# Vision-transformer layer: patch embedding, causal attention, routed expert feed-forward

A Trainium2 kernel in raw Bass, and a series of changes to it. Each change is traced through the code, then its result is given.

The kernel embeds 592 tokens in five tiles of 128, normalises them, runs causal 16-head attention in 16 units, and sends each token to one of eight experts, with conditional tiles for experts that receive more than 128 tokens. The tensor engine accumulates in the eight banks of one PSUM tensor `ps`; the scalar and vector engines empty those banks, and GPSIMD computes the powers and issues the gathers and scatters. Expert weights and gathered rows pass through rings of four slots, while `xt`, `gt`, `ysum` and `yout` have two halves each. Every engine runs its own instruction queue, and counting semaphores order the queues: a producer raises a semaphore, most of them named in `q`, and a consumer waits for a running total. Each PSUM bank serves several phases, so a wait on the last reader stands before a bank's next writer.

## The inputs

The reference program's inputs, by name, type and shape:

~~~text
x: float32 [16, 96, 96, 3]
cls_tok: float32 [1, 1, 256]
L0_tok_W_proj: float32 [256, 768]
L0_tok_b_proj: float32 [256]
L0_tok_pos_emb: float32 [36, 256]
L0_attn_W_qkv: float32 [256, 768]
L0_attn_b_qkv: float32 [768]
L0_attn_W_out: float32 [256, 256]
L0_attn_b_out: float32 [256]
L0_ffn_w_red: float32 [256, 16]
L0_ffn_wg: float32 [8, 16]
L0_ffn_w1: float32 [8, 256, 1024]
L0_ffn_b1: float32 [8, 1024]
L0_ffn_w2: float32 [8, 1024, 256]
L0_ffn_b2: float32 [8, 256]
~~~

## The kernel

This version passes the check below. Parts that the changes do not touch are left out, as marked.

~~~python
from contextlib import ExitStack
import numpy as np
import concourse.bass as bass
from concourse import mybir
ALU = mybir.AluOpType
ACT = mybir.ActivationFunctionType
F32 = mybir.dt.float32
BF16 = mybir.dt.bfloat16
U32 = mybir.dt.uint32
I32 = mybir.dt.int32
AX = mybir.AxisListType
B, PATCHES, D, HEADS, DH = 16, 36, 256, 16, 16
S = PATCHES + 1
T = B * S
P = 128
NT = -(-T // P)
TP = NT * P
TAIL = T - (NT - 1) * P
PD = 768
KE = PD // P
KD = D // P
HH = HEADS // KD
HS = HH * S
PAIRS = B // 2
UNITS = PAIRS * KD
ROW_B = 64
ROWS = ROW_B + S
GH = 3
CH = -(-HH // GH)
GS = GH * S
VW = DH + 1
VI = HEADS * VW
E, F = 8, 1024
FT = F // P
SLOTS = E * P
OVF = (T + E * (P - 1)) // P - E
RING = 4
EPS = 1e-5
FAR = 4096.0
NOROW = 1024
_F = {}
_at = 0
for _name, _n in (("ident", P), ("kmask", HH), ("vmask", 2 * HEADS), ("revidx", E), ("keyoff", NT),
                  ("valid", NT), ("thr", OVF), ("tri", E * E), ("tilenum", OVF), ("pow", 2),
                  ("iota", SLOTS)):
    _F[_name] = (_at, _at + _n)
    _at += _n
NF = _at
_B = {}
_at = 0
for _name, _n in (("ident", ROW_B), ("causal", HS), ("ones", P), ("before", P), ("token", 3 * NT)):
    _B[_name] = (_at, _at + _n)
    _at += _n
NB = _at
PROJ_AT = {2 * (-(-min(P * (j + 1), T) // (2 * S)) - 1) + 1 + 4: j for j in range(NT)}
STEPS = max(PROJ_AT) + 4
def constants():
    cf = np.zeros((P, NF), np.float32)
    p = np.arange(P)
    def put(name, v):
        a, b = _F[name]
        cf[:, a:b] = v
    put("ident", np.eye(P))
    put("kmask", p[:, None] // DH == np.arange(HH)[None])
    h = np.arange(2 * HEADS) % HH
    put("vmask", p[:, None] // S == (h % GH)[None])
    put("revidx", E - np.arange(E)[None])
    tok = p[:, None] + P * np.arange(NT)[None]
    put("keyoff", E * P + FAR * (tok >= T))
    put("valid", tok < T)
    put("thr", P * (1 + np.arange(OVF))[None])
    put("tri", (np.arange(E)[:, None] >= np.arange(E)[None]).reshape(1, -1))
    put("tilenum", np.arange(OVF)[None])
    put("pow", np.array([[-0.5, 0.5]]))
    put("iota", np.arange(SLOTS)[None])
    cb = np.zeros((P, NB), np.float32)
    def putb(name, v):
        a, b = _B[name]
        cb[:, a:b] = v
    putb("ident", np.eye(P)[:, :ROW_B])
    causal = np.where(np.arange(S)[None] <= p[:, None], 0.0, -1e30)
    putb("causal", np.tile(causal, (1, HH)))
    putb("ones", 1.0)
    putb("before", p[:, None] < p[None])
    putb("token", np.stack([tok // 8, tok % 8, np.ones_like(tok)], -1).reshape(P, -1))
    sel = np.zeros((S + 1, TP), np.float32)
    t = np.arange(T)
    sel[t % S, t] = 1.0
    sel[S, t] = t % S > 0
    return cf, cb.astype(np.dtype("bfloat16")), sel
def vit_tower(nc, embed_in, table, w_qkv, b_qk, b_v, w_out, b_out, wg, w_red_t, w1, b1, w2, b2,
              cf_d, cb_d, sel_d, out):
    ctx = ExitStack()
    with ctx:
        def sb(name, shape, dt=F32):
            return ctx.enter_context(nc.sbuf_tensor(name, shape, dt))
        def sem(name):
            return ctx.enter_context(nc.semaphore(name))
        hz_d = nc.dram_tensor("hz_scratch", [TP, 2 * D], F32, kind="Internal").ap()
        cf = sb("cf", [P, NF])
        cb = sb("cb", [P, NB], BF16)
        def C(name):
            a, b = _F[name]
            return cf[:, a:b]
        def CB(name):
            a, b = _B[name]
            return cb[:, a:b]
        ident = C("ident")
        sel = sb("sel", [S + 1, TP])
        tab = sb("tab", [S + 1, D])
        wqkv = sb("wqkv", [P, KD, 3 * D])
        wout = sb("wout", [P, KD, D])
        bqk = sb("bqk", [P, 2 * KD])
# ... lines 114 to 126 left out
        G = sb("G", [P, KD, E])
# ... lines 128 to 174 left out
        NTILE = E + OVF
# ... lines 176 to 194 left out
        def late(n):
            at[0] += n
            return early[:, at[0] - n:at[0]]
        rows = late(RING * 2 * D).rearrange("p (r n) -> p r n", r=RING)
        gt = late(2 * FT * P).rearrange("p (b f n) -> p b f n", b=2, f=FT)
# ... lines 200 to 205 left out
        ps = ctx.enter_context(nc.psum_tensor("ps", [P, 8, 512], F32))
        BS, BP, BO, BV, BZ = 0, 2, 4, 6, 7
        cum = ps[:, 5, 64:64 + NT * E].rearrange("p (j e) -> p j e", e=E)
        cntp = ps[:, 5, 112:112 + E]
        lgp = [ps[:, bank, 320:320 + NT * E].rearrange("p (j e) -> p j e", e=E) for bank in (BZ, BV)]
        EARLY = 2
        infp = ps[:, 4, 128:128 + 6 * (E + OVF)].rearrange("p (t c) -> p t c", c=6)
        names = """loaded_sel loaded_tab loaded_cf loaded_cb loaded_wqkv loaded_wout loaded_bqk
            loaded_bv loaded_bout loaded_b1 loaded_b2 loaded_wg loaded_wred
            embedded h_saved veps_ready rstd_ready xn_ready xnt_ps xnt_ready thrice_ready
            wg_sq wg_norm wgn_ready wgnt_ps wgnt_ready g_ps g_ready bqs_ready
            qk_ps k_ready q_ready kbd_dve kbd_act v_zeroed v_ps v_ready pads_ready
            scores_ps shifted_ready probs_ready probst_ps probst_ready o_ps o_ready ot_ps ot_ready
            hb_ready proj_ps veps2_ready rstd2_ready h2_ready z_ready zt_ps zt_ready logits_ps
            hz_stored hot_ready low_ready elow_ready cum_ps info_ready place_ready info_ps slots_ready
            xt_ps xt_ready hidden_ps gelu_ready y_ps y_ready
            meta_ready oplace_ready oinfo_ps oslots_ready
            dve_chain""".split()
        q = {n: sem(n) for n in names}
        loaded_emb = [sem(f"loaded_emb{k}") for k in range(KE)]
        loaded_w = [sem(f"loaded_w{r}") for r in range(RING)]
        scattered = [sem(f"scattered{b}") for b in range(2)]
        gathered = [sem(f"gathered{r}") for r in range(RING)]
        block = ctx.enter_context(nc.Block())
        def used_columns(ap):
            return ap.rearrange("p (a s) -> p a s", a=2)[:, :, 0:S]
        def tile_of(t):
            b1t = b1s[:, t, :] if t < E else b1o[:, t - E, :]
            b2t = b2s[:, t, :] if t < E else b2o[:, t - E, :]
            return t % RING, b1t, b2t
        @block.sync
        def _(sp):
            for k in range(KE):
                sp.dma_start(emb[:, k, :], embed_in[k]).then_inc(loaded_emb[k], 16)
            sp.dma_start(wqkv[:, :, :], w_qkv.rearrange("(k p) n -> p k n", p=P)).then_inc(q["loaded_wqkv"], 16)
            sp.dma_start(wout[:, :, :], w_out.rearrange("(k p) n -> p k n", p=P)).then_inc(q["loaded_wout"], 16)
            def load_expert(t):
                r = t % RING
                if t >= RING:
                    sp.wait_ge(q["y_ps"], t - RING + 1)
                sp.dma_start(w1s[:, r, :, :], w1[t].rearrange("(k p) f -> p k f", p=P)).then_inc(loaded_w[r], 16)
                sp.dma_start(w2s[:, r, :, :], w2[t].rearrange("(k p) d -> p k d", p=P)).then_inc(loaded_w[r], 16)
            for t in range(RING - 1):
                load_expert(t)
            for j in range(NT):
                if j == 2:
                    sp.wait_ge(q["v_ps"], PAIRS)
                    load_expert(RING - 1)
                sp.wait_ge(q["z_ready"], j + 1)
                sp.dma_start(hz_d[j * P:(j + 1) * P, :], hz[:, j, :]).then_inc(q["hz_stored"], 16)
            for t in range(RING, E):
                load_expert(t)
            sp.wait_ge(q["meta_ready"], 1)
            n = sp.value_load(meta[0:1, OVF:OVF + 1], min_val=0, max_val=OVF)
            for i in range(OVF):
                with sp.If(n > i):
                    e = sp.value_load(meta[0:1, i:i + 1], min_val=0, max_val=E - 1)
                    r = (E + i) % RING
                    sp.wait_ge(q["y_ps"], E + i - RING + 1)
                    sp.dma_start(w1s[:, r, :, :],
                                 w1[bass.ds(e, 1)].rearrange("o (k p) f -> p (o k) f", p=P)).then_inc(loaded_w[r], 16)
                    sp.dma_start(w2s[:, r, :, :],
                                 w2[bass.ds(e, 1)].rearrange("o (k p) d -> p (o k) d", p=P)).then_inc(loaded_w[r], 16)
                    sp.dma_start(b1o[:, i, :],
                                 b1[bass.ds(e, 1)].rearrange("o p f -> p (o f)")).then_inc(loaded_w[r], 16)
                    sp.dma_start(b2o[:, i, :], b2[bass.ds(e, 1)].partition_broadcast(P).rearrange("p o d -> p (o d)"))\
                      .then_inc(loaded_w[r], 16)
            for b in range(2):
                sp.wait_ge(scattered[b], 16 * E // 2)
        @block.scalar
        def _(act):
            act.dma_start(sel[:, :], sel_d).then_inc(q["loaded_sel"], 16)
            act.dma_start(tab[:, :], table).then_inc(q["loaded_tab"], 16)
            act.dma_start(cf[:, :], cf_d).then_inc(q["loaded_cf"], 16)
            act.dma_start(wgs[:, :], wg).then_inc(q["loaded_wg"], 16)
            act.dma_start(wredt[:, :], w_red_t).then_inc(q["loaded_wred"], 16)
            act.dma_start(cb[:, :], cb_d).then_inc(q["loaded_cb"], 16)
            act.dma_start(bqk[:, :], b_qk).then_inc(q["loaded_bqk"], 16)
            act.dma_start(bv[:, :], b_v).then_inc(q["loaded_bv"], 16)
            act.dma_start(bout[:, :], b_out.partition_broadcast(P)).then_inc(q["loaded_bout"], 16)
            act.dma_start(b1s[:, :, :], b1.rearrange("e p f -> p e f")).then_inc(q["loaded_b1"], 16)
            act.dma_start(b2s[:, :, :], b2.partition_broadcast(P)).then_inc(q["loaded_b2"], 16)
            for j in range(NT):
                act.wait_ge(q["embedded"], j + 1)
                nc.scalar.activation(h[:, j, :], ps[:, j, 0:D], ACT.Copy).then_inc(q["h_saved"], 1)
            for j in range(NT):
                act.wait_ge(q["xnt_ps"], j + 1)
                nc.scalar.activation(xnt[:, :, j * P:(j + 1) * P],
                                     ps[:, 5 + 2 * (j % 2), 0:KD * P].rearrange("p (k n) -> p k n", k=KD),
                                     ACT.Copy).then_inc(q["xnt_ready"], 1)
            act.wait_ge(q["xnt_ready"], NT)
            for k in range(KD):
                nc.scalar.activation(thrice[k].rearrange("p (b r s) -> p b r s", r=GH, s=S),
                                     xnt[:, k, 0:T].rearrange("p (b s) -> p b s", s=S).unsqueeze(2)
                                     .to_broadcast([P, B, GH, S]), ACT.Copy).then_inc(q["thrice_ready"], 1)
            act.wait_ge(q["bqs_ready"], 1)
            act.wait_ge(q["pads_ready"], 1)
            for c in range(KD):
                act.wait_ge(q["qk_ps"], KD + c + 1)
                nc.scalar.activation(qt[:, c, 0:T].rearrange("p (a n) -> p a n", a=2),
                                     ps[:, 2 + 2 * c:4 + 2 * c, 0:T // 2],
# ... lines 307 to 314 left out
            for i in range(STEPS):
# ... lines 316 to 334 left out
                if i - 2 in PROJ_AT:
# ... lines 336 to 339 left out
                    nc.scalar.activation(zt[:, j % 2, :, :],
                                         ps[:, BZ, 0:KD * P].rearrange("p (k n) -> p k n", k=KD),
                                         ACT.Copy).then_inc(q["zt_ready"], 1)
            act.wait_ge(q["low_ready"], 1)
            nc.scalar.activation(elow[:, :, :], low[:, :, :], ACT.Exp).then_inc(q["elow_ready"], 1)
            act.wait_ge(q["loaded_b1"], 16)
            def gelu(t):
                b1t = tile_of(t)[1]
                if t >= 2:
                    act.wait_ge(q["y_ps"], t - 1)
                for f in range(FT):
                    if f % 4 == 0:
                        act.wait_ge(q["hidden_ps"], 2 * t + f // 4 + 1)
                    nc.scalar.activation(gt[:, t % 2, f, :],
                                         ps[:, 2 * (t % 2) + f // 4, (f % 4) * P:(f % 4 + 1) * P],
                                         ACT.Gelu, bias=b1t[:, f:f + 1]).then_inc(q["gelu_ready"], 1)
            for t in range(E):
                gelu(t)
            act.wait_ge(q["meta_ready"], 1)
            n = act.value_load(meta[0:1, OVF:OVF + 1], min_val=0, max_val=OVF)
            for i in range(OVF):
                with act.If(n > i):
                    act.wait_ge(loaded_w[i % RING], 32 * 2 + 64)
                    gelu(E + i)
        @block.tensor
        def _(pe):
            pe.wait_ge(q["wgn_ready"], 1)
            nc.tensor.transpose(ps[0:16, BZ, 0:E], wgn[:, :], ident[0:E, 0:E]).then_inc(q["wgnt_ps"], 1)
            pe.wait_ge(q["wgnt_ready"], 1)
            pe.wait_ge(q["loaded_wred"], 16)
            for k in range(KD):
                m = nc.tensor.matmul(ps[:, BZ, 16 + k * E:16 + (k + 1) * E], wredt[:, k * P:(k + 1) * P], wgnt[:, :],
                                     start=True, stop=True)
            m.then_inc(q["g_ps"], 1)
            pe.wait_ge(q["g_ready"], 1)
            pe.wait_ge(q["loaded_sel"], 16)
            pe.wait_ge(q["loaded_tab"], 16)
            for j in range(NT):
                nc.tensor.matmul(ps[:, j, 0:D], sel[:, j * P:(j + 1) * P], tab[:, :], start=True, stop=False)
            def embed(k, j):
                return nc.tensor.matmul(ps[:, j, 0:D], emb[:, k, j * P:(j + 1) * P], emb[:, k, TP:TP + D],
                                        start=False, stop=(k == KE - 1))
            for k in range(KE - 3):
                pe.wait_ge(loaded_emb[k], 16)
                for j in range(NT):
                    embed(k, j)
            for k in range(KE - 3, KE):
                pe.wait_ge(loaded_emb[k], 16)
            for j in range(NT):
                for k in range(KE - 3, KE):
                    m = embed(k, j)
                m.then_inc(q["embedded"], 1)
            def turn_normalised(j):
                pe.wait_ge(q["xn_ready"], j + 1)
                if j >= 2:
                    pe.wait_ge(q["xnt_ready"], j - 1)
                for k in range(KD):
                    m = nc.tensor.transpose(ps[:, 5 + 2 * (j % 2), k * P:(k + 1) * P], xn[:, j, k * P:(k + 1) * P], ident)
                m.then_inc(q["xnt_ps"], 1)
            HALF = T // 2
            for j in range(-(-HALF // P)):
                turn_normalised(j)
            pe.wait_ge(q["loaded_wqkv"], 16)
            pe.wait_ge(q["h_saved"], NT)
            pe.wait_ge(q["g_ready"], 1)
            pe.wait_ge(q["xnt_ready"], -(-HALF // P))
            for a in range(2):
                for n, (col, bank) in enumerate(((D, 0), (D + P, 6), (0, 2), (P, 4))):
                    for k in range(KD):
                        m = nc.tensor.matmul(ps[:, bank + a, 0:HALF], wqkv[:, k, col:col + P],
                                             xnt[:, k, a * HALF:(a + 1) * HALF], start=(k == 0), stop=(k == KD - 1))
                    if a:
                        m.then_inc(q["qk_ps"], 1)
                if a == 0:
                    for j in range(-(-HALF // P), NT):
                        turn_normalised(j)
                    pe.wait_ge(q["xnt_ready"], NT)
            def values(pair):
                if pair >= 1:
                    pe.wait_ge(q["v_ready"], pair)
                else:
                    pe.wait_ge(q["k_ready"], 2)
                    pe.wait_ge(q["thrice_ready"], KD)
                for a in range(2):
                    t0 = (2 * pair + a) * GS
                    for k in range(KD):
                        lhs = thrice[k][:, t0:t0 + GS]
                        m = nc.tensor.matmul(ps[0:GS, BV, a * D:(a + 1) * D], lhs, wqkv[:, k, 2 * D:3 * D],
                                             start=(k == 0), stop=(k == KD - 1))
                m.then_inc(q["v_ps"], 1)
            def scores(u):
                pair, c = u // 2, u % 2
                bank = BS + u % 2
                if u < 2:
                    pe.wait_ge(q["q_ready"], u + 1)
# ... lines 435 to 439 left out
                for a, w in ((0, ROW_B), (1, S)):
                    t0 = (2 * pair + a) * S
                    nc.tensor.matmul(ps[a * ROW_B:a * ROW_B + w, bank, 0:HS], qt[:, c, t0:t0 + w],
                                     kbd[:, c, 2 * pair + a, :, :].rearrange("p h s -> p (h s)"), start=True, stop=False)
                for a, w in ((0, ROW_B), (1, S)):
                    m = nc.tensor.matmul(ps[a * ROW_B:a * ROW_B + w, bank, 0:HS], CB("ident")[0:S, 0:w],
                                         CB("causal")[0:S, :], start=False, stop=True)
                m.then_inc(q["scores_ps"], 1)
            def transposed(u):
                pe.wait_ge(q["probs_ready"], u + 1)
                if u >= 2:
                    pe.wait_ge(q["probst_ready"], u - 1)
                for g in range(CH):
                    m = nc.tensor.transpose(ps[0:GS, BP + u % 2, g * ROWS:(g + 1) * ROWS],
                                            probs[:, u % 2, g * GS:(g + 1) * GS], ident[0:ROWS, 0:ROWS])
                m.then_inc(q["probst_ps"], 1)
# ... lines 456 to 468 left out
            def turned(u):
                pe.wait_ge(q["o_ready"], u + 1)
                nc.tensor.transpose(ps[:, BO + u % 2, 320:320 + ROWS], o[:, u % 2, :], ident[0:ROWS, 0:ROWS])\
                    .then_inc(q["ot_ps"], 1)
# ... lines 473 to 523 left out
            def slot_info(t, c):
                for j in range(NT):
                    m = nc.tensor.matmul(infp[:, t, :], place[:, j, c:c + P], info[:, j, :],
                                         start=(j == 0), stop=(j == NT - 1))
                return m
            pe.wait_ge(q["info_ready"], 1)
            for part, (t0, t1) in enumerate(((0, 2), (2, E))):
# ... lines 531 to 533 left out
                m.then_inc(q["info_ps"], 1)
            def turn_rows(t):
                pe.wait_ge(gathered[t % RING], 16 * (t // RING + 1))
                if t >= 2:
                    pe.wait_ge(q["xt_ready"], t - 1)
                for k in range(KD):
                    m = nc.tensor.transpose(ps[:, 6 + t % 2, k * P:(k + 1) * P],
                                            rows[:, t % RING, D + k * P:D + (k + 1) * P], ident)
                m.then_inc(q["xt_ps"], 1)
            def hidden(t):
                r = t % RING
                pe.wait_ge(loaded_w[r], 32 * (t // RING + 1) + (32 if t >= E else 0))
                pe.wait_ge(q["xt_ready"], t + 1)
                if t >= 2:
                    pe.wait_ge(q["gelu_ready"], FT * (t - 1))
                for f in range(FT):
                    for k in range(KD):
                        m = nc.tensor.matmul(ps[:, 2 * (t % 2) + f // 4, (f % 4) * P:(f % 4 + 1) * P],
                                             w1s[:, r, k, f * P:(f + 1) * P], xt[:, t % 2, k, :],
                                             start=(k == 0), stop=(k == KD - 1))
                    if f % 4 == 3:
                        m.then_inc(q["hidden_ps"], 1)
            def down(t):
                r = t % RING
                if t >= 2:
                    pe.wait_ge(q["y_ready"], t - 1)
                for f in range(FT):
                    pe.wait_ge(q["gelu_ready"], FT * t + f + 1)
                    m = nc.tensor.matmul(ps[:, 4 + t % 2, 0:D], gt[:, t % 2, f, :], w2s[:, r, f, :],
                                         start=(f == 0), stop=(f == FT - 1))
                m.then_inc(q["y_ps"], 1)
            turn_rows(0)
            hidden(0)
            turn_rows(1)
            for t in range(1, E):
                hidden(t)
                if t + 1 < E:
                    turn_rows(t + 1)
                down(t - 1)
            down(E - 1)
            pe.wait_ge(q["meta_ready"], 1)
            n = pe.value_load(meta[0:1, OVF:OVF + 1], min_val=0, max_val=OVF)
            with pe.If(n > 0):
                pe.wait_ge(q["oplace_ready"], 1)
                pe.wait_ge(q["y_ready"], E - 1)
                for i in range(OVF):
                    m = slot_info(E + i, i * P)
                m.then_inc(q["oinfo_ps"], 1)
            for i in range(OVF):
                with pe.If(n > i):
                    turn_rows(E + i)
                    hidden(E + i)
                    down(E + i)
        @block.vector
        def _(dve):
            chain = [0]
            def link(ins):
                chain[0] += 1
                ins.then_inc(q["dve_chain"], 1)
                dve.wait_ge(q["dve_chain"], chain[0])
            V = nc.vector
# ... lines 595 to 599 left out
            link(V.reciprocal(wgv[:, 3:4], wgv[:, 2:3]))
            V.tensor_scalar(wgn[:, :], wgs[:, :], wgv[:, 3:4], None, ALU.mult).then_inc(q["wgn_ready"], 1)
            dve.wait_ge(q["loaded_bqk"], 16)
            V.tensor_scalar(bqs[:, :], bqk[:, 0:KD], DH ** -0.5, None, ALU.mult).then_inc(q["bqs_ready"], 1)
            def norm_stats(src, st, m, ve, j, signal):
                link(V.bn_stats(st[:, j, :], src))
                link(V.bn_aggr(m[:, j, :], st[:, j, :]))
                V.tensor_scalar(ve[:, j:j + 1], m[:, j, 1:2], EPS, None, ALU.add).then_inc(signal, 1)
            def norm_apply(dst, src, m, rs, j):
                return V.tensor_scalar(dst, src, m[:, j, 0:1], rs[:, j:j + 1], ALU.subtract, ALU.mult)
            dve.wait_ge(q["wgnt_ps"], 1)
            V.tensor_copy(wgnt[:, :], ps[0:16, BZ, 0:E]).then_inc(q["wgnt_ready"], 1)
            dve.wait_ge(q["g_ps"], 1)
            V.tensor_copy(G[:, :, :], ps[:, BZ, 16:16 + KD * E].rearrange("p (k e) -> p k e", e=E))\
                .then_inc(q["g_ready"], 1)
            for j in range(NT + 1):
                if j < NT:
                    dve.wait_ge(q["h_saved"], j + 1)
                    norm_stats(h[:, j, :], stats, mv, veps, j, q["veps_ready"])
                if j:
                    dve.wait_ge(q["rstd_ready"], j)
                    norm_apply(xn[:, j - 1, :], h[:, j - 1, :], mv, rstd, j - 1).then_inc(q["xn_ready"], 1)
            for c in range(KD):
                dve.wait_ge(q["qk_ps"], c + 1)
                V.tensor_scalar(kt[:, c, :].rearrange("p (a n) -> p a n", a=2), ps[:, 6 * c:6 * c + 2, 0:T // 2],
                                bqk[:, KD + c:KD + c + 1], None, ALU.add).then_inc(q["k_ready"], 1)
                dve.wait_ge(q["k_ready"], c + 1)
                for hd in range(HH if c == 0 else 5):
                    V.tensor_scalar(kbd[:, c, :, hd, :], kt[:, c, :].rearrange("p (b s) -> p b s", s=S),
                                    C("kmask")[:, hd:hd + 1], None, ALU.mult).then_inc(q["kbd_dve"], 1)
            def values(pair):
                if pair == 0:
                    dve.wait_ge(q["v_zeroed"], 2)
                dve.wait_ge(q["v_ps"], pair + 1)
                V.tensor_tensor(
                    vbd[:, 2 * pair * VI:2 * (pair + 1) * VI].rearrange("p (h w) -> p h w", w=VW)[:, :, 0:DH],
                    ps[0:GS, BV, :].rearrange("p (h w) -> p h w", w=DH),
                    C("vmask")[0:GS, :].unsqueeze(2).to_broadcast([GS, 2 * HEADS, DH]), ALU.mult).then_inc(q["v_ready"], 1)
            values(0)
            for i in range(STEPS):
                if i < UNITS:
                    s3 = ps[0:ROWS, BS + i % 2, 0:HS].rearrange("p (h s) -> p h s", s=S)
                    dve.wait_ge(q["scores_ps"], i + 1)
                    link(V.tensor_reduce(negmax[:, i % 2, :], s3, AX.X, ALU.max, negate=True))
                    if i >= 2:
                        dve.wait_ge(q["probs_ready"], i - 1)
# ... lines 646 to 664 left out
                if i in PROJ_AT:
                    j = PROJ_AT[i]
                    dve.wait_ge(q["proj_ps"], j + 1)
                    dve.wait_ge(q["hb_ready"], j + 1)
                    V.tensor_tensor(hz[:, j, 0:D], ps[:, BZ, 0:D], h[:, j, :], ALU.add).then_inc(q["h2_ready"], 1)
                    dve.wait_ge(q["h2_ready"], j + 1)
                    norm_stats(hz[:, j, 0:D], stats2, mv2, veps2, j, q["veps2_ready"])
# ... lines 672 to 697 left out
            def places(c0, c1):
                for j in range(NT):
                    m = V.tensor_scalar(place[:, j, c0:c1], C("iota")[:, c0:c1], key[:, j:j + 1], None, ALU.is_equal)
                m.then_inc(q["place_ready"], 1)
# ... lines 702 to 711 left out
            def slots(t0, t1, signal):
                link(V.tensor_copy(inf[:, t0:t1, :], infp[:, t0:t1, :]))
                V.scalar_tensor_tensor(rowf[:, t0:t1], inf[:, t0:t1, 0], 8.0, inf[:, t0:t1, 1], ALU.mult, ALU.add)
                V.tensor_scalar(skip[:, t0:t1], inf[:, t0:t1, 2], -float(NOROW), float(NOROW), ALU.mult, ALU.add)
                link(V.tensor_tensor(sc2[:, t0:t1], inf[:, t0:t1, 3], inf[:, t0:t1, 4], ALU.add))
                V.tensor_tensor(slotscore[:, t0:t1], sc2[:, t0:t1], inf[:, t0:t1, 5], ALU.add)
                link(V.tensor_tensor(srowu[:, t0:t1], rowf[:, t0:t1], skip[:, t0:t1], ALU.add))
                V.tensor_copy(growu[:, t0:t1], rowf[:, t0:t1]).then_inc(signal, 1)
# ... lines 720 to 723 left out
            slots(2, E, q["slots_ready"])
            def overflow():
                link(V.tensor_tensor(over[:, :, :], cnt[:, :].unsqueeze(2).to_broadcast([P, E, OVF]),
                                     C("thr").unsqueeze(1).to_broadcast([P, E, OVF]), ALU.is_gt))
                link(V.tensor_reduce(novf[:, :], over[:, :, :], AX.X, ALU.add))
                link(V.tensor_tensor(pre[:, :, :], C("tri").rearrange("p (a b) -> p a b", b=E),
                                     novf[:, :].unsqueeze(1).to_broadcast([P, E, E]), ALU.mult))
                link(V.tensor_reduce(incl[:, :], pre[:, :, :], AX.X, ALU.add))
                V.tensor_tensor(excl[:, :], incl[:, :], novf[:, :], ALU.subtract)
                link(V.tensor_tensor(tcmp[:, :, :], incl[:, :].unsqueeze(1).to_broadcast([P, OVF, E]),
                                     C("tilenum").unsqueeze(2).to_broadcast([P, OVF, E]), ALU.is_le))
                link(V.tensor_reduce(teid[:, 0:OVF], tcmp[:, :, :], AX.X, ALU.add))
                V.tensor_scalar(meta[:, 0:OVF], teid[:, 0:OVF], float(E - 1), None, ALU.min)
                link(V.tensor_copy(meta[:, OVF:OVF + 1], incl[:, E - 1:E]))
                link(V.tensor_tensor(rtmp[:, :, :], hot[:, :, :], over_j(excl[:, :]), ALU.mult))
                V.tensor_scalar(okey[:, 0, :], rank[:, :], float(P), -FAR, ALU.is_ge, ALU.mult)
                link(V.tensor_reduce(tbase[:, :], rtmp[:, :, :], AX.X, ALU.add))
                link(V.scalar_tensor_tensor(okey[:, 1, :], tbase[:, :], float(P), rank[:, :], ALU.mult, ALU.add))
                V.scalar_tensor_tensor(okey[:, 2, :], okey[:, 1, :], FAR - P, okey[:, 0, :], ALU.add, ALU.add)\
                    .then_inc(q["meta_ready"], 1)
            def rows_turned(t):
                dve.wait_ge(q["xt_ps"], t + 1)
                if t >= 2:
                    dve.wait_ge(q["hidden_ps"], 2 * (t - 1))
                V.tensor_copy(xt[:, t % 2, :, :],
                              ps[:, 6 + t % 2, 0:D].rearrange("p (k n) -> p k n", k=KD))\
                    .then_inc(q["xt_ready"], 1)
            def result(t):
                b2t = tile_of(t)[2]
                dve.wait_ge(q["y_ps"], t + 1)
                c = V.tensor_tensor(ysum[:, t % 2, :], ps[:, 4 + t % 2, 0:D], b2t, ALU.add)
                link(c)
                if t >= 2:
                    dve.wait_ge(scattered[t % 2], 16 * (t // 2))
                V.scalar_tensor_tensor(yout[:, t % 2, :], ysum[:, t % 2, :], slotscore[:, t:t + 1],
                                       rows[:, t % RING, 0:D], ALU.mult, ALU.add).then_inc(q["y_ready"], 1)
            dve.wait_ge(q["loaded_b2"], 16)
            rows_turned(0)
            rows_turned(1)
            overflow()
            for t in range(1, E):
                if t + 1 < E:
                    rows_turned(t + 1)
                result(t - 1)
            result(E - 1)
            dve.wait_ge(q["meta_ready"], 1)
            n = dve.value_load(meta[0:1, OVF:OVF + 1], min_val=0, max_val=OVF)
            with dve.If(n > 0):
                for j in range(NT):
                    m = V.tensor_scalar(place[:, j, 0:OVF * P], C("iota")[:, 0:OVF * P], okey[:, 2, j:j + 1], None,
                                        ALU.is_equal)
                m.then_inc(q["oplace_ready"], 1)
                dve.wait_ge(q["oinfo_ps"], 1)
                slots(E, E + OVF, q["oslots_ready"])
            for i in range(OVF):
                with dve.If(n > i):
                    rows_turned(E + i)
                    result(E + i)
        @block.gpsimd
        def _(pool):
            pool.memset(qt[:, :, T:TP], 0.0)
            pool.memset(ot[:, :, T:TP], 0.0)
            pool.memset(probs[:, :, HS:(HH + 1) * S], 0.0).then_inc(q["pads_ready"], 1)
            pool.wait_ge(q["loaded_cf"], 16)
            pool.wait_ge(q["wg_sq"], 1)
            pool.tensor_tensor(wgv[:, 1:2], wgv[:, 0:1], C("pow")[0:E, 1:2], ALU.pow).then_inc(q["wg_norm"], 1)
            for j in range(NT):
                pool.wait_ge(q["veps_ready"], j + 1)
                pool.tensor_tensor(rstd[:, j:j + 1], veps[:, j:j + 1], C("pow")[:, 0:1], ALU.pow)\
                    .then_inc(q["rstd_ready"], 1)
            pool.memset(vbd, 0.0).then_inc(q["v_zeroed"], 1)
            pool.wait_ge(q["v_zeroed"], 1)
            pool.tensor_copy(
                vbd[:, 0:B * VI].rearrange("p (a h w) -> p a h w", a=B // 2, w=VW)[:, :, :, DH],
                C("vmask")[0:GS, :].unsqueeze(1).to_broadcast([GS, B // 2, 2 * HEADS])).then_inc(q["v_zeroed"], 1)
            pool.wait_ge(q["loaded_bout"], 16)
            for j in range(NT):
                pool.wait_ge(q["xn_ready"], j + 1)
                pool.tensor_tensor(h[:, j, :], h[:, j, :], bout[:, :], ALU.add).then_inc(q["hb_ready"], 1)
            for j in range(NT):
                pool.wait_ge(q["veps2_ready"], j + 1)
                pool.tensor_tensor(rstd2[:, j:j + 1], veps2[:, j:j + 1], C("pow")[:, 0:1], ALU.pow)\
                    .then_inc(q["rstd2_ready"], 1)
            def gather(t):
                pool.indirect_dma_start(rows[:, t % RING, :], None, hz_d,
                                        bass.IndirectOffsetOnAxis(growu[:, t:t + 1], 0)).then_inc(gathered[t % RING], 16)
            def scatter(t):
                pool.wait_ge(q["y_ready"], t + 1)
                pool.indirect_dma_start(out, bass.IndirectOffsetOnAxis(srowu[:, t:t + 1], 0), yout[:, t % 2, :], None,
                                        bounds_check=T - 1, oob_is_err=False).then_inc(scattered[t % 2], 16)
            pool.wait_ge(q["hz_stored"], 16 * NT)
            for t in range(RING):
                pool.wait_ge(q["slots_ready"], 1 if t < 2 else 2)
                gather(t)
            for t in range(E):
                scatter(t)
                if t + RING < E:
                    gather(t + RING)
            pool.wait_ge(q["meta_ready"], 1)
            n = pool.value_load(meta[0:1, OVF:OVF + 1], min_val=0, max_val=OVF)
            with pool.If(n > 0):
                pool.wait_ge(q["oslots_ready"], 1)
                pool.nop()
            for i in range(OVF):
                with pool.If(n > i):
                    gather(E + i)
                    scatter(E + i)
                    pool.wait_ge(scattered[i % 2], 16 * ((E + i) // 2 + 1))
_OUT = ((B, S, D), "float32")
def kernel(**inputs):
    import concourse.bacc as _bacc
    from concourse.bass_utils import run_bass_kernel_spmd as _run
    a = {n: np.ascontiguousarray(v) for n, v in inputs.items()}
    x = a["x"].reshape(B, 6, 16, 6, 16, 3).transpose(2, 4, 5, 0, 1, 3).reshape(PD, B, PATCHES)
    emb = np.zeros((PD, TP + D), np.float32)
    emb[:, :T].reshape(PD, B, S)[:, :, 1:] = x
    emb[:, TP:] = a["L0_tok_W_proj"].T
    table = np.concatenate([a["cls_tok"].reshape(1, D), a["L0_tok_pos_emb"], a["L0_tok_b_proj"].reshape(1, D)])
    bqkv = a["L0_attn_b_qkv"].reshape(3 * KD, P)
    cf, cb, sel = constants()
    arrays = {
        "embed_in": emb.reshape(KE, P, TP + D),
        "table": table,
        "w_qkv": a["L0_attn_W_qkv"],
        "b_qk": bqkv[0:2 * KD].T,
        "b_v": bqkv[2 * KD:].T,
        "w_out": a["L0_attn_W_out"],
        "b_out": a["L0_attn_b_out"],
        "wg": a["L0_ffn_wg"],
        "w_red_t": a["L0_ffn_w_red"].T,
        "w1": a["L0_ffn_w1"],
        "b1": a["L0_ffn_b1"].reshape(E, FT, P).transpose(0, 2, 1),
        "w2": a["L0_ffn_w2"],
        "b2": a["L0_ffn_b2"],
        "const_f32": cf,
        "const_bf16": cb,
        "const_sel": sel,
    }
    arrays = {n: np.ascontiguousarray(v) for n, v in arrays.items()}
    nc = _bacc.Bacc("TRN2", target_bir_lowering=False, num_devices=1)
    args = [nc.dram_tensor(n, v.shape, mybir.dt.from_np(v.dtype), kind="ExternalInput").ap() for n, v in arrays.items()]
    out = nc.dram_tensor("out", [T, D], F32, kind="ExternalOutput").ap()
    vit_tower(nc, *args, out)
    r = _run(nc, [arrays], core_ids=[0])
    return r.results[0]["out"].reshape(_OUT[0])
~~~

## The check

Each version is built for the chip and then run in the instruction-level simulator with its race detector on. The run must end, and the outputs must be finite and agree with the reference within bounds. A version can fail by a data race (a PSUM bank conflict among them), a semaphore race, a deadlock, NaN or inf, wrong values, a read of memory that it has not written, or a refusal by the build. The simulator fills memory that was never written with NaN and refuses most reads of bytes that still belong to an earlier tile.

## Change 1, to the kernel above

~~~diff
--- before.py
+++ after.py
@@ -73,6 +73,7 @@
     put("tilenum", np.arange(OVF)[None])
     put("pow", np.array([[-0.5, 0.5]]))
     put("iota", np.arange(SLOTS)[None])
+    import ml_dtypes
     cb = np.zeros((P, NB), np.float32)
     def putb(name, v):
         a, b = _B[name]
@@ -291,7 +292,7 @@
             for j in range(NT):
                 act.wait_ge(q["xnt_ps"], j + 1)
                 nc.scalar.activation(xnt[:, :, j * P:(j + 1) * P],
-                                     ps[:, 5 + 2 * (j % 2), 0:KD * P].rearrange("p (k n) -> p k n", k=KD),
+                                     ps[:, 5 + j % 2, 0:KD * P].rearrange("p (k n) -> p k n", k=KD),
                                      ACT.Copy).then_inc(q["xnt_ready"], 1)
             act.wait_ge(q["xnt_ready"], NT)
             for k in range(KD):
@@ -564,11 +565,9 @@
                 m.then_inc(q["y_ps"], 1)
             turn_rows(0)
             hidden(0)
-            turn_rows(1)
             for t in range(1, E):
+                turn_rows(t)
                 hidden(t)
-                if t + 1 < E:
-                    turn_rows(t + 1)
                 down(t - 1)
             down(E - 1)
             pe.wait_ge(q["meta_ready"], 1)
@@ -607,11 +606,6 @@
                 V.tensor_scalar(ve[:, j:j + 1], m[:, j, 1:2], EPS, None, ALU.add).then_inc(signal, 1)
             def norm_apply(dst, src, m, rs, j):
                 return V.tensor_scalar(dst, src, m[:, j, 0:1], rs[:, j:j + 1], ALU.subtract, ALU.mult)
-            dve.wait_ge(q["wgnt_ps"], 1)
-            V.tensor_copy(wgnt[:, :], ps[0:16, BZ, 0:E]).then_inc(q["wgnt_ready"], 1)
-            dve.wait_ge(q["g_ps"], 1)
-            V.tensor_copy(G[:, :, :], ps[:, BZ, 16:16 + KD * E].rearrange("p (k e) -> p k e", e=E))\
-                .then_inc(q["g_ready"], 1)
             for j in range(NT + 1):
                 if j < NT:
                     dve.wait_ge(q["h_saved"], j + 1)
@@ -619,6 +613,11 @@
                 if j:
                     dve.wait_ge(q["rstd_ready"], j)
                     norm_apply(xn[:, j - 1, :], h[:, j - 1, :], mv, rstd, j - 1).then_inc(q["xn_ready"], 1)
+            dve.wait_ge(q["wgnt_ps"], 1)
+            V.tensor_copy(wgnt[:, :], ps[0:16, BZ, 0:E]).then_inc(q["wgnt_ready"], 1)
+            dve.wait_ge(q["g_ps"], 1)
+            V.tensor_copy(G[:, :, :], ps[:, BZ, 16:16 + KD * E].rearrange("p (k e) -> p k e", e=E))\
+                .then_inc(q["g_ready"], 1)
             for c in range(KD):
                 dve.wait_ge(q["qk_ps"], c + 1)
                 V.tensor_scalar(kt[:, c, :].rearrange("p (a n) -> p a n", a=2), ps[:, 6 * c:6 * c + 2, 0:T // 2],
@@ -759,11 +758,10 @@
                                        rows[:, t % RING, 0:D], ALU.mult, ALU.add).then_inc(q["y_ready"], 1)
             dve.wait_ge(q["loaded_b2"], 16)
             rows_turned(0)
-            rows_turned(1)
-            overflow()
             for t in range(1, E):
-                if t + 1 < E:
-                    rows_turned(t + 1)
+                rows_turned(t)
+                if t == 1:
+                    overflow()
                 result(t - 1)
             result(E - 1)
             dve.wait_ge(q["meta_ready"], 1)
~~~

The change has the scalar engine read `xnt` from bank `5 + j % 2`, moves the vector copies into `wgnt` and `G` behind the normalisation loop, reorders `turn_rows`, `rows_turned` and `overflow`, and imports `ml_dtypes`. Two things are to be checked: whether each `turn_normalised` transpose writes the bank its scalar copy reads, and whether the tensor queue's `wgnt_ready` and `g_ready` waits can be met before `embedded` is signalled.

`turn_normalised(j)` still transposes into `ps[:, 5 + 2 * (j % 2), k * P:(k + 1) * P]`, bank 5 for even `j` and bank 7 for odd `j`. The scalar copy now reads `ps[:, 5 + j % 2, 0:KD * P]`, bank 5 or 6. At `j` = 1 the writer uses bank 7 and the reader bank 6. That is a fault, but the copy waits for `xnt_ps` and so lies beyond the embedding.

The tensor queue transposes `wgn`, raises `wgnt_ps` to 1 and stops at `pe.wait_ge(q["wgnt_ready"], 1)`, ahead of every embedding matmul. The vector line that raises `wgnt_ready` now follows `for j in range(NT + 1):`, whose first pass waits for `h_saved` to reach 1. The scalar engine raises `h_saved` only after `act.wait_ge(q["embedded"], j + 1)`, and `embedded` is raised behind the tensor queue's wait.

All three counts stay at 0: tensor waits for vector, vector for scalar, scalar for tensor. GPSIMD also waits, for the `veps_ready` that `norm_stats` would raise. The bank fault is never reached.

Verdict: it deadlocks.

Result: the version deadlocked.

~~~text
DeadlockException: Deadlock detected!
simulate(): machine quiescent with 36 timeline(s) still parked — deadlock:
  core 0 I-1636: parked on SemWait { wait: SyncWait { sync_type: semaphore, id: 114, ant_name: Some("h_saved"), wait_mode: sem_ge_imm, wait_value: Some(1), wait_reg: None }, receive_overhead_ns: 7 }
  core 0 I-1638: parked on DeviceAcquire { device: Engine { engine: DVE, component: WAIT_STAGE }, role: OTHER, parts: DeviceParts { mask: 65535, mode: 0 } }
  core 0 I-1640: parked on DeviceAcquire { device: Engine { engine: DVE, component: WAIT_STAGE }, role: OTHER, parts: DeviceParts { mask: 65535, mode: 0 } }
  core 0 I-1642: parked on DeviceAcquire { device: Engine { engine: DVE, component: WAIT_STAGE }, role: OTHER, parts: DeviceParts { mask: 65535, mode: 0 } }
[cut]
~~~

## Change 2, to the kernel above

~~~diff
--- before.py
+++ after.py
@@ -291,7 +291,7 @@
             for j in range(NT):
                 act.wait_ge(q["xnt_ps"], j + 1)
                 nc.scalar.activation(xnt[:, :, j * P:(j + 1) * P],
-                                     ps[:, 5 + 2 * (j % 2), 0:KD * P].rearrange("p (k n) -> p k n", k=KD),
+                                     ps[:, 5 + j % 2, 0:KD * P].rearrange("p (k n) -> p k n", k=KD),
                                      ACT.Copy).then_inc(q["xnt_ready"], 1)
             act.wait_ge(q["xnt_ready"], NT)
             for k in range(KD):
@@ -363,6 +363,17 @@
                     gelu(E + i)
         @block.tensor
         def _(pe):
+            pe.wait_ge(q["loaded_sel"], 16)
+            pe.wait_ge(q["loaded_tab"], 16)
+            for j in range(NT):
+                nc.tensor.matmul(ps[:, j, 0:D], sel[:, j * P:(j + 1) * P], tab[:, :], start=True, stop=False)
+            for k in range(KE):
+                pe.wait_ge(loaded_emb[k], 16)
+                for j in range(NT):
+                    m = nc.tensor.matmul(ps[:, j, 0:D], emb[:, k, j * P:(j + 1) * P], emb[:, k, TP:TP + D],
+                                         start=False, stop=(k == KE - 1))
+                    if k == KE - 1:
+                        m.then_inc(q["embedded"], 1)
             pe.wait_ge(q["wgn_ready"], 1)
             nc.tensor.transpose(ps[0:16, BZ, 0:E], wgn[:, :], ident[0:E, 0:E]).then_inc(q["wgnt_ps"], 1)
             pe.wait_ge(q["wgnt_ready"], 1)
@@ -371,49 +382,23 @@
                 m = nc.tensor.matmul(ps[:, BZ, 16 + k * E:16 + (k + 1) * E], wredt[:, k * P:(k + 1) * P], wgnt[:, :],
                                      start=True, stop=True)
             m.then_inc(q["g_ps"], 1)
-            pe.wait_ge(q["g_ready"], 1)
-            pe.wait_ge(q["loaded_sel"], 16)
-            pe.wait_ge(q["loaded_tab"], 16)
             for j in range(NT):
-                nc.tensor.matmul(ps[:, j, 0:D], sel[:, j * P:(j + 1) * P], tab[:, :], start=True, stop=False)
-            def embed(k, j):
-                return nc.tensor.matmul(ps[:, j, 0:D], emb[:, k, j * P:(j + 1) * P], emb[:, k, TP:TP + D],
-                                        start=False, stop=(k == KE - 1))
-            for k in range(KE - 3):
-                pe.wait_ge(loaded_emb[k], 16)
-                for j in range(NT):
-                    embed(k, j)
-            for k in range(KE - 3, KE):
-                pe.wait_ge(loaded_emb[k], 16)
-            for j in range(NT):
-                for k in range(KE - 3, KE):
-                    m = embed(k, j)
-                m.then_inc(q["embedded"], 1)
-            def turn_normalised(j):
                 pe.wait_ge(q["xn_ready"], j + 1)
                 if j >= 2:
                     pe.wait_ge(q["xnt_ready"], j - 1)
                 for k in range(KD):
-                    m = nc.tensor.transpose(ps[:, 5 + 2 * (j % 2), k * P:(k + 1) * P], xn[:, j, k * P:(k + 1) * P], ident)
+                    m = nc.tensor.transpose(ps[:, 5 + j % 2, k * P:(k + 1) * P], xn[:, j, k * P:(k + 1) * P], ident)
                 m.then_inc(q["xnt_ps"], 1)
-            HALF = T // 2
-            for j in range(-(-HALF // P)):
-                turn_normalised(j)
             pe.wait_ge(q["loaded_wqkv"], 16)
+            pe.wait_ge(q["xnt_ready"], NT)
             pe.wait_ge(q["h_saved"], NT)
             pe.wait_ge(q["g_ready"], 1)
-            pe.wait_ge(q["xnt_ready"], -(-HALF // P))
-            for a in range(2):
-                for n, (col, bank) in enumerate(((D, 0), (D + P, 6), (0, 2), (P, 4))):
+            for m_, (col, bank) in enumerate(((D, 0), (D + P, 6), (0, 2), (P, 4))):
+                for a in range(2):
                     for k in range(KD):
-                        m = nc.tensor.matmul(ps[:, bank + a, 0:HALF], wqkv[:, k, col:col + P],
-                                             xnt[:, k, a * HALF:(a + 1) * HALF], start=(k == 0), stop=(k == KD - 1))
-                    if a:
-                        m.then_inc(q["qk_ps"], 1)
-                if a == 0:
-                    for j in range(-(-HALF // P), NT):
-                        turn_normalised(j)
-                    pe.wait_ge(q["xnt_ready"], NT)
+                        m = nc.tensor.matmul(ps[:, bank + a, 0:T // 2], wqkv[:, k, col:col + P],
+                                             xnt[:, k, a * T // 2:(a + 1) * T // 2], start=(k == 0), stop=(k == KD - 1))
+                m.then_inc(q["qk_ps"], 1)
             def values(pair):
                 if pair >= 1:
                     pe.wait_ge(q["v_ready"], pair)
@@ -607,11 +592,6 @@
                 V.tensor_scalar(ve[:, j:j + 1], m[:, j, 1:2], EPS, None, ALU.add).then_inc(signal, 1)
             def norm_apply(dst, src, m, rs, j):
                 return V.tensor_scalar(dst, src, m[:, j, 0:1], rs[:, j:j + 1], ALU.subtract, ALU.mult)
-            dve.wait_ge(q["wgnt_ps"], 1)
-            V.tensor_copy(wgnt[:, :], ps[0:16, BZ, 0:E]).then_inc(q["wgnt_ready"], 1)
-            dve.wait_ge(q["g_ps"], 1)
-            V.tensor_copy(G[:, :, :], ps[:, BZ, 16:16 + KD * E].rearrange("p (k e) -> p k e", e=E))\
-                .then_inc(q["g_ready"], 1)
             for j in range(NT + 1):
                 if j < NT:
                     dve.wait_ge(q["h_saved"], j + 1)
@@ -619,6 +599,11 @@
                 if j:
                     dve.wait_ge(q["rstd_ready"], j)
                     norm_apply(xn[:, j - 1, :], h[:, j - 1, :], mv, rstd, j - 1).then_inc(q["xn_ready"], 1)
+            dve.wait_ge(q["wgnt_ps"], 1)
+            V.tensor_copy(wgnt[:, :], ps[0:16, BZ, 0:E]).then_inc(q["wgnt_ready"], 1)
+            dve.wait_ge(q["g_ps"], 1)
+            V.tensor_copy(G[:, :, :], ps[:, BZ, 16:16 + KD * E].rearrange("p (k e) -> p k e", e=E))\
+                .then_inc(q["g_ready"], 1)
             for c in range(KD):
                 dve.wait_ge(q["qk_ps"], c + 1)
                 V.tensor_scalar(kt[:, c, :].rearrange("p (a n) -> p a n", a=2), ps[:, 6 * c:6 * c + 2, 0:T // 2],
@@ -759,11 +744,10 @@
                                        rows[:, t % RING, 0:D], ALU.mult, ALU.add).then_inc(q["y_ready"], 1)
             dve.wait_ge(q["loaded_b2"], 16)
             rows_turned(0)
-            rows_turned(1)
-            overflow()
             for t in range(1, E):
-                if t + 1 < E:
-                    rows_turned(t + 1)
+                rows_turned(t)
+                if t == 1:
+                    overflow()
                 result(t - 1)
             result(E - 1)
             dve.wait_ge(q["meta_ready"], 1)
~~~

The change runs the embedding before the gate products, transposes all of `xn` through banks 5 and 6 before the projections, and moves the vector engine's `wgnt` and `G` copies and its `rows_turned` calls later. Two things are to be checked: whether every read of banks 5 to 7 finishes before the projections overwrite them, and whether `hidden` and `rows_turned` can always meet each other's waits.

The transposes and the scalar copies both use `5 + j % 2`, banks 5, 6, 5, 6, 5, and from `j` = 2 a transpose waits for `xnt_ready` at `j - 1`, the copy two tiles back. The vector engine reads bank 7 for `wgnt` and then `G`. The projections stand behind `xnt_ready` at 5, `h_saved` at 5 and `g_ready` at 1, and the `G` copy that raises `g_ready` follows the `wgnt` copy, whose end the tensor queue had awaited. Every read of banks 5 to 7 is finished by then. The vector copies need `h_saved` at 5, which rests on `embedded`, now raised ahead of the `wgnt_ready` wait.

The vector queue runs `rows_turned(t)` behind `result(t - 2)`, which needs `y_ps` at `t - 1` from `down(t - 2)`. The tensor order is `hidden(t - 1)`, `turn_rows(t)`, `down(t - 2)`, `hidden(t)`, so both needs precede the wait in `hidden(t)`. In return `rows_turned(t)` waits for `hidden_ps` at `2 * (t - 1)`, completed by `hidden(t - 2)`, which is earlier still. Neither of these waits can hold up the other.

Verdict: it passes the check.

Result: the version passed the check.

## Change 3, to the kernel above

~~~diff
--- before.py
+++ after.py
@@ -389,6 +389,14 @@
                 for k in range(KE - 3, KE):
                     m = embed(k, j)
                 m.then_inc(q["embedded"], 1)
+            pe.wait_ge(q["wgn_ready"], 1)
+            nc.tensor.transpose(ps[0:16, BZ, 0:E], wgn[:, :], ident[0:E, 0:E]).then_inc(q["wgnt_ps"], 1)
+            pe.wait_ge(q["wgnt_ready"], 1)
+            pe.wait_ge(q["loaded_wred"], 16)
+            for k in range(KD):
+                m = nc.tensor.matmul(ps[:, BZ, 16 + k * E:16 + (k + 1) * E], wredt[:, k * P:(k + 1) * P], wgnt[:, :],
+                                     start=True, stop=True)
+            m.then_inc(q["g_ps"], 1)
             def turn_normalised(j):
                 pe.wait_ge(q["xn_ready"], j + 1)
                 if j >= 2:
@@ -607,11 +615,6 @@
                 V.tensor_scalar(ve[:, j:j + 1], m[:, j, 1:2], EPS, None, ALU.add).then_inc(signal, 1)
             def norm_apply(dst, src, m, rs, j):
                 return V.tensor_scalar(dst, src, m[:, j, 0:1], rs[:, j:j + 1], ALU.subtract, ALU.mult)
-            dve.wait_ge(q["wgnt_ps"], 1)
-            V.tensor_copy(wgnt[:, :], ps[0:16, BZ, 0:E]).then_inc(q["wgnt_ready"], 1)
-            dve.wait_ge(q["g_ps"], 1)
-            V.tensor_copy(G[:, :, :], ps[:, BZ, 16:16 + KD * E].rearrange("p (k e) -> p k e", e=E))\
-                .then_inc(q["g_ready"], 1)
             for j in range(NT + 1):
                 if j < NT:
                     dve.wait_ge(q["h_saved"], j + 1)
@@ -619,6 +622,11 @@
                 if j:
                     dve.wait_ge(q["rstd_ready"], j)
                     norm_apply(xn[:, j - 1, :], h[:, j - 1, :], mv, rstd, j - 1).then_inc(q["xn_ready"], 1)
+            dve.wait_ge(q["wgnt_ps"], 1)
+            V.tensor_copy(wgnt[:, :], ps[0:16, BZ, 0:E]).then_inc(q["wgnt_ready"], 1)
+            dve.wait_ge(q["g_ps"], 1)
+            V.tensor_copy(G[:, :, :], ps[:, BZ, 16:16 + KD * E].rearrange("p (k e) -> p k e", e=E))\
+                .then_inc(q["g_ready"], 1)
             for c in range(KD):
                 dve.wait_ge(q["qk_ps"], c + 1)
                 V.tensor_scalar(kt[:, c, :].rearrange("p (a n) -> p a n", a=2), ps[:, 6 * c:6 * c + 2, 0:T // 2],
~~~

The change adds a second copy of the gate transpose and products after the embedding and moves the vector copies into `wgnt` and `G` behind the normalisation loop. Two things are to be checked: whether both gate passes' writes to bank `BZ` are ordered against the vector copies, and whether the first `wgnt_ready` wait can be met before the tensor queue reaches the embedding.

In each gate pass the transpose writes columns 0 to 7 of bank 7 and the products write columns 16 to 31. The vector engine reads the first group for `wgnt` and raises `wgnt_ready`, then reads the second for `G` and raises `g_ready`. The first pass ends with `pe.wait_ge(q["g_ready"], 1)`, and the second pass lies behind that line and the embedding. The second writes are therefore ordered after both vector reads.

The first pass itself holds `pe.wait_ge(q["wgnt_ready"], 1)`, placed before the embedding. The copy that raises `wgnt_ready` now follows `for j in range(NT + 1):` on the vector queue. That loop opens with `dve.wait_ge(q["h_saved"], j + 1)`, a wait for 1. The scalar engine raises `h_saved` after `embedded` reaches `j + 1`, and the tensor queue raises `embedded` in matmuls behind its wait.

`wgnt_ready`, `h_saved` and `embedded` are all 0, and each needs the next one. GPSIMD stops as well, since `veps_ready` is raised in `norm_stats` behind the `h_saved` wait. No queue in the circle can move.

Verdict: it deadlocks.

Result: the version deadlocked.

~~~text
DeadlockException: Deadlock detected!
simulate(): machine quiescent with 36 timeline(s) still parked — deadlock:
  core 0 I-1642: parked on SemWait { wait: SyncWait { sync_type: semaphore, id: 114, ant_name: Some("h_saved"), wait_mode: sem_ge_imm, wait_value: Some(1), wait_reg: None }, receive_overhead_ns: 7 }
  core 0 I-1644: parked on DeviceAcquire { device: Engine { engine: DVE, component: WAIT_STAGE }, role: OTHER, parts: DeviceParts { mask: 65535, mode: 0 } }
  core 0 I-1646: parked on DeviceAcquire { device: Engine { engine: DVE, component: WAIT_STAGE }, role: OTHER, parts: DeviceParts { mask: 65535, mode: 0 } }
  core 0 I-1648: parked on DeviceAcquire { device: Engine { engine: DVE, component: WAIT_STAGE }, role: OTHER, parts: DeviceParts { mask: 65535, mode: 0 } }
[cut]
~~~

## Change 4, on top of change 2

~~~diff
--- before.py
+++ after.py
@@ -73,6 +73,7 @@
     put("tilenum", np.arange(OVF)[None])
     put("pow", np.array([[-0.5, 0.5]]))
     put("iota", np.arange(SLOTS)[None])
+    import ml_dtypes
     cb = np.zeros((P, NB), np.float32)
     def putb(name, v):
         a, b = _B[name]
@@ -87,7 +88,7 @@
     t = np.arange(T)
     sel[t % S, t] = 1.0
     sel[S, t] = t % S > 0
-    return cf, cb.astype(np.dtype("bfloat16")), sel
+    return cf, cb.astype(ml_dtypes.bfloat16), sel
 def vit_tower(nc, embed_in, table, w_qkv, b_qk, b_v, w_out, b_out, wg, w_red_t, w1, b1, w2, b2,
               cf_d, cb_d, sel_d, out):
     ctx = ExitStack()
@@ -549,11 +550,9 @@
                 m.then_inc(q["y_ps"], 1)
             turn_rows(0)
             hidden(0)
-            turn_rows(1)
             for t in range(1, E):
+                turn_rows(t)
                 hidden(t)
-                if t + 1 < E:
-                    turn_rows(t + 1)
                 down(t - 1)
             down(E - 1)
             pe.wait_ge(q["meta_ready"], 1)
~~~

The change casts the bf16 constants with `ml_dtypes.bfloat16` and issues `turn_rows(t)` immediately before `hidden(t)` in the tensor engine's expert loop. Two things are to be checked: whether the `xt_ready` wait in `hidden(t)` can be met with `rows_turned(t)` queued behind `result(t - 2)`, and whether `turn_rows(t)` writes its bank only after `rows_turned(t - 2)` has read it.

In iteration `t` the tensor queue issues `turn_rows(t)`, `hidden(t)`, `down(t - 1)`, so `down(t - 2)` belongs to the iteration before. The vector queue reaches `rows_turned(t)` behind `result(t - 2)`, which waits for `y_ps` at `t - 1`, the increment of `down(t - 2)`. Its wait on `scattered` concerns `scatter(t - 4)`, enabled by `result(t - 4)`. `rows_turned(t)` then needs `xt_ps` at `t + 1` from `turn_rows(t)` and `hidden_ps` at `2 * (t - 1)`, reached by `hidden(t - 2)`. All of these stand before `hidden(t)` on the tensor queue, so its wait for `xt_ready` at `t + 1` can be met.

`turn_rows(t)` writes bank `6 + t % 2`, last used by tile `t - 2`. For `t >= 2` it runs `pe.wait_ge(q["xt_ready"], t - 1)`, and each `rows_turned` adds one, in order, so the count `t - 1` is the increment of `rows_turned(t - 2)`, attached to the copy that reads the bank. That copy sits behind `result(t - 4)`, whose `down(t - 4)` was issued earlier. The wait orders the bank and can be met.

Verdict: it passes the check.

Result: the version passed the check.

## Change 5, on top of change 2

~~~diff
--- before.py
+++ after.py
@@ -549,11 +549,9 @@
                 m.then_inc(q["y_ps"], 1)
             turn_rows(0)
             hidden(0)
-            turn_rows(1)
             for t in range(1, E):
+                turn_rows(t)
                 hidden(t)
-                if t + 1 < E:
-                    turn_rows(t + 1)
                 down(t - 1)
             down(E - 1)
             pe.wait_ge(q["meta_ready"], 1)
@@ -744,10 +742,11 @@
                                        rows[:, t % RING, 0:D], ALU.mult, ALU.add).then_inc(q["y_ready"], 1)
             dve.wait_ge(q["loaded_b2"], 16)
             rows_turned(0)
+            rows_turned(1)
+            overflow()
             for t in range(1, E):
-                rows_turned(t)
-                if t == 1:
-                    overflow()
+                if t + 1 < E:
+                    rows_turned(t + 1)
                 result(t - 1)
             result(E - 1)
             dve.wait_ge(q["meta_ready"], 1)
~~~

The change issues `turn_rows(t)` just before `hidden(t)` on the tensor engine, while the vector engine calls `rows_turned(t + 1)` before `result(t - 1)` and runs `overflow` after `rows_turned(1)`. Two things are to be checked: whether the `xt_ps` wait in `rows_turned(t + 1)` can be met before `result(t - 1)` runs, and whether each `y_ready` wait in `down` is met by an already reachable `result`.

On the vector queue `rows_turned(t + 1)` stands ahead of `result(t - 1)` and needs `xt_ps` at `t + 2`, raised by `turn_rows(t + 1)`. The tensor queue reaches that call after `hidden(t)` and `down(t - 1)`. `hidden(t)` needs `xt_ready` at `t + 1` from `rows_turned(t)`, one `rows_turned` call back. `down(t - 1)` needs `y_ready` at `t - 2`, the increment of `result(t - 3)`. For `t + 1 >= RING` the gather of tile `t + 1` follows `scatter(t - 3)`, which waits for the same `result(t - 3)`. All of these precede `rows_turned(t + 1)` on the vector queue, and none needs `result(t - 1)`, so the wait can be met.

In general `down(t)` waits for `y_ready` at `t - 1`, reached by `result(t - 2)`. The vector queue issues `result(t - 2)` after `rows_turned(t)`, and it waits for `y_ps` at `t - 1` from `down(t - 2)`, two calls before `down(t)`. For `down(7)` the need is 6, from `result(5)`, which stands behind `rows_turned(7)` and needs `down(5)` and `scatter(3)`; `turn_rows(7)` and `down(5)` are issued before `down(7)`, and `scatter(3)` needs `result(3)`, which is earlier still. Each wait looks back to a reachable call.

Verdict: it passes the check.

Result: the version passed the check.

## Change 6, on top of change 4

~~~diff
--- before.py
+++ after.py
@@ -219,13 +219,12 @@
             scores_ps shifted_ready probs_ready probst_ps probst_ready o_ps o_ready ot_ps ot_ready
             hb_ready proj_ps veps2_ready rstd2_ready h2_ready z_ready zt_ps zt_ready logits_ps
             hz_stored hot_ready low_ready elow_ready cum_ps info_ready place_ready info_ps slots_ready
-            xt_ps xt_ready hidden_ps gelu_ready y_ps y_ready
+            xt_ps xt_ready hidden_ps gelu_ready y_ps y_ready scattered
             meta_ready oplace_ready oinfo_ps oslots_ready
             dve_chain""".split()
         q = {n: sem(n) for n in names}
         loaded_emb = [sem(f"loaded_emb{k}") for k in range(KE)]
         loaded_w = [sem(f"loaded_w{r}") for r in range(RING)]
-        scattered = [sem(f"scattered{b}") for b in range(2)]
         gathered = [sem(f"gathered{r}") for r in range(RING)]
         block = ctx.enter_context(nc.Block())
         def used_columns(ap):
@@ -271,8 +270,7 @@
                                  b1[bass.ds(e, 1)].rearrange("o p f -> p (o f)")).then_inc(loaded_w[r], 16)
                     sp.dma_start(b2o[:, i, :], b2[bass.ds(e, 1)].partition_broadcast(P).rearrange("p o d -> p (o d)"))\
                       .then_inc(loaded_w[r], 16)
-            for b in range(2):
-                sp.wait_ge(scattered[b], 16 * E // 2)
+            sp.wait_ge(q["scattered"], 16 * E)
         @block.scalar
         def _(act):
             act.dma_start(sel[:, :], sel_d).then_inc(q["loaded_sel"], 16)
@@ -738,7 +736,7 @@
                 c = V.tensor_tensor(ysum[:, t % 2, :], ps[:, 4 + t % 2, 0:D], b2t, ALU.add)
                 link(c)
                 if t >= 2:
-                    dve.wait_ge(scattered[t % 2], 16 * (t // 2))
+                    dve.wait_ge(q["scattered"], 16 * (t - 1))
                 V.scalar_tensor_tensor(yout[:, t % 2, :], ysum[:, t % 2, :], slotscore[:, t:t + 1],
                                        rows[:, t % RING, 0:D], ALU.mult, ALU.add).then_inc(q["y_ready"], 1)
             dve.wait_ge(q["loaded_b2"], 16)
@@ -793,7 +791,7 @@
             def scatter(t):
                 pool.wait_ge(q["y_ready"], t + 1)
                 pool.indirect_dma_start(out, bass.IndirectOffsetOnAxis(srowu[:, t:t + 1], 0), yout[:, t % 2, :], None,
-                                        bounds_check=T - 1, oob_is_err=False).then_inc(scattered[t % 2], 16)
+                                        bounds_check=T - 1, oob_is_err=False).then_inc(q["scattered"], 16)
             pool.wait_ge(q["hz_stored"], 16 * NT)
             for t in range(RING):
                 pool.wait_ge(q["slots_ready"], 1 if t < 2 else 2)
@@ -811,7 +809,7 @@
                 with pool.If(n > i):
                     gather(E + i)
                     scatter(E + i)
-                    pool.wait_ge(scattered[i % 2], 16 * ((E + i) // 2 + 1))
+                    pool.wait_ge(q["scattered"], 16 * (E + i + 1))
 _OUT = ((B, S, D), "float32")
 def kernel(**inputs):
     import concourse.bacc as _bacc
~~~

The change replaces the two `scattered` semaphores, one per half of `yout`, with a single `q["scattered"]` and rewrites its waits as running totals. Two things are to be checked: whether the final and overflow waits match the number of scatters issued, and whether reaching `16 * (t - 1)` in `result(t)` shows that `scatter(t - 2)` has finished with `yout[:, t % 2, :]`.

The `E` = 8 scatters add 16 each, 128 in all, and the sync engine waits for `16 * E`, which is 128. An overflow tile `E + i` is scatter number `E + i + 1`, and GPSIMD then waits for `16 * (E + i + 1)`. Those totals match the scatters issued.

`result(t)` waits for `16 * (t - 1)` before it rewrites `yout[:, t % 2, :]`. For `t` = 2 that is 16, meant as `scatter(0)` finished. By then `result(1)` has raised `y_ready` to 2, which lets GPSIMD issue `scatter(1)`; between the two scatters its queue holds `gather(4)` and the `y_ready` wait, with no wait on `scattered`. Both DMAs can be in flight and both add to the one semaphore.

The Trainium skill's page "DMA: Bandwidth & Descriptors" states that a DMA's engines post their increments independently, so two in flight on one semaphore can fill a count together. Fifteen from `scatter(0)` and one from `scatter(1)` already make 16. The vector engine may then overwrite `yout[:, 0, :]` while `scatter(0)` still reads it.

Verdict: it fails with a semaphore race.

Result: the version failed with a semaphore race.

~~~text
SemaphoreRace: DVE (I-2079) waits for semaphore $171 scattered >= 16, which can be met by Pool (I-2256) (incremented it to 16) and also by Pool (I-2263) (incremented it to 32): on hardware the wait may pass after either.
~~~
